# Raw-Bass pre-norm block: windowed rotary attention, top-2 routing with scatter into expert regions, a looped expert pipeline and the final combine

A Trainium2 kernel in raw Bass, reviewed for correctness before it was run.

## The reference

~~~python
import numpy as np
import jax
import jax.numpy as jnp
def _softmax(x, axis=-1):
    return jax.nn.softmax(x, axis=axis)
def _gelu(x):
    return jax.nn.gelu(x, approximate=True)
def _silu(x):
    return jax.nn.silu(x)
def _sigmoid(x):
    return jax.nn.sigmoid(x)
def _layernorm(x, axis=-1, eps=1e-05):
    m = jnp.mean(x, axis=axis, keepdims=True)
    v = jnp.var(x, axis=axis, keepdims=True)
    return (x - m) / jnp.sqrt(v + eps)
def _scatter_add(tgt, idx, src, axis=0):
    return tgt.at[idx].add(src)
def _segment_sum(src, seg, n):
    return jax.ops.segment_sum(src, seg, n)
kernel_name = 'mk_seq_preln_d1_jaxref_r8_da4def'
def setup_inputs(seed: int=0):
    np.random.seed(seed)
    _w = jnp.asarray
    def _L0_attn_setup():
        import jax, jax.numpy as jnp
        import numpy as np
        DIM = 128
        DIM_HEAD = 64
        HEADS = DIM // DIM_HEAD
        WINDOW = 32
        EPS = 1e-05
        def _rotate_half(x):
            x1, x2 = jnp.split(x, 2, axis=-1)
            return jnp.concatenate((-x2, x1), axis=-1)
        key = jax.random.key(seed)
        k0, k1, k2 = jax.random.split(key, 3)
        B, T = (2, 256)
        x = jax.random.normal(k0, (B, T, DIM), dtype=jnp.float32)
        ln_w = jnp.ones((DIM,), dtype=jnp.float32)
        ln_b = jnp.zeros((DIM,), dtype=jnp.float32)
        w_qkv = jax.random.normal(k1, (3 * DIM, DIM), dtype=jnp.float32) * (1.0 / np.sqrt(DIM))
        w_out = jax.random.normal(k2, (DIM, DIM), dtype=jnp.float32) * (1.0 / np.sqrt(DIM))
        return {'x': x, 'ln_w': ln_w, 'ln_b': ln_b, 'w_qkv': w_qkv, 'w_out': w_out}
    _L0_attn_in = _L0_attn_setup()
    def _L0_ffn_setup():
        import jax, jax.numpy as jnp
        import numpy as np
        E, H, I, K = (8, 128, 256, 2)
        B, S = (4, 256)
        key = jax.random.key(seed)
        k1, k2, k3, k4 = jax.random.split(key, 4)
        x = jax.random.normal(k1, (B, S, H), dtype=jnp.float32)
        router_w = jax.random.uniform(k2, (E, H), dtype=jnp.float32, minval=-1.0, maxval=1.0) / np.sqrt(H).astype(np.float32)
        w13 = jax.random.normal(k3, (E, H, 2 * I), dtype=jnp.float32) * 0.02
        w2 = jax.random.normal(k4, (E, I, H), dtype=jnp.float32) * 0.02
        return {'x': x, 'router_w': router_w, 'w13': w13, 'w2': w2}
    _L0_ffn_in = _L0_ffn_setup()
    _d = {'L0_attn_x': _L0_attn_in['x'], 'L0_attn_ln_w': _L0_attn_in['ln_w'], 'L0_attn_ln_b': _L0_attn_in['ln_b'], 'L0_attn_w_qkv': _L0_attn_in['w_qkv'], 'L0_attn_w_out': _L0_attn_in['w_out'], 'L0_ffn_router_w': _L0_ffn_in['router_w'], 'L0_ffn_w13': _L0_ffn_in['w13'], 'L0_ffn_w2': _L0_ffn_in['w2']}
    _x0 = _d['L0_attn_x']
    _d['L0_attn_x'] = jax.random.normal(jax.random.fold_in(jax.random.key(seed), 1), (4, 1024, 128), dtype=_x0.dtype)
    del _x0
    return _d
def reference(L0_attn_x, L0_attn_ln_w, L0_attn_ln_b, L0_attn_w_qkv, L0_attn_w_out, L0_ffn_router_w, L0_ffn_w13, L0_ffn_w2):
    def _L0_attn_ref(x, ln_w, ln_b, w_qkv, w_out):
        import jax, jax.numpy as jnp
        import numpy as np
        DIM = 128
        DIM_HEAD = 64
        HEADS = DIM // DIM_HEAD
        WINDOW = 32
        EPS = 1e-05
        def _rotate_half(x):
            x1, x2 = jnp.split(x, 2, axis=-1)
            return jnp.concatenate((-x2, x1), axis=-1)
        B, T, C = x.shape
        residual = x
        mu = jnp.mean(x, axis=-1, keepdims=True)
        var = jnp.mean(jnp.square(x - mu), axis=-1, keepdims=True)
        xn = (x - mu) * jax.lax.rsqrt(var + EPS) * ln_w + ln_b
        qkv = xn @ w_qkv.T
        q, k, v = jnp.split(qkv, 3, axis=-1)
        def to_heads(t):
            return t.reshape(B, T, HEADS, DIM_HEAD).transpose(0, 2, 1, 3)
        q, k, v = (to_heads(q), to_heads(k), to_heads(v))
        inv_freq = 1.0 / 10000.0 ** (jnp.arange(0, DIM_HEAD, 2, dtype=jnp.float32) / DIM_HEAD)
        t_pos = jnp.arange(T, dtype=jnp.float32)
        freqs = t_pos[:, None] * inv_freq[None, :]
        freqs = jnp.concatenate((freqs, freqs), axis=-1)
        cos, sin = (jnp.cos(freqs), jnp.sin(freqs))
        q = q * cos + _rotate_half(q) * sin
        k = k * cos + _rotate_half(k) * sin
        pos = jnp.arange(T)
        mask = (pos[:, None] >= pos[None, :]) & (pos[:, None] - pos[None, :] < WINDOW)
        scale = 1.0 / np.sqrt(DIM_HEAD)
        scores = jnp.einsum('bhqd,bhkd->bhqk', q, k) * scale
        scores = jnp.where(mask, scores, jnp.float32(-1e+30))
        attn = jax.nn.softmax(scores, axis=-1)
        out = jnp.einsum('bhqk,bhkd->bhqd', attn, v)
        out = out.transpose(0, 2, 1, 3).reshape(B, T, C) @ w_out.T
        return out + residual
    def _L0_ffn_ref(x, router_w, w13, w2):
        import jax, jax.numpy as jnp
        import numpy as np
        E, H, I, K = (8, 128, 256, 2)
        B, S = (4, 256)
        logits = jnp.einsum('bsh,eh->bse', x, router_w)
        probs = jax.nn.softmax(logits, axis=-1)
        weights, indices = jax.lax.top_k(probs, K)
        weights = weights / (weights.sum(axis=-1, keepdims=True) + 1e-06)
        h13 = jnp.einsum('bsh,ehi->bsei', x, w13)
        gate, up = jnp.split(h13, 2, axis=-1)
        h = jax.nn.silu(gate) * up
        y = jnp.einsum('bsei,eih->bseh', h, w2)
        y_sel = jnp.take_along_axis(y, indices[..., None], axis=2)
        return (y_sel * weights[..., None]).sum(axis=2)
    x = L0_attn_x
    x = x + _L0_attn_ref(_layernorm(x, axis=-1), L0_attn_ln_w, L0_attn_ln_b, L0_attn_w_qkv, L0_attn_w_out)
    x = x + _L0_ffn_ref(_layernorm(x, axis=-1), L0_ffn_router_w, L0_ffn_w13, L0_ffn_w2)
    return x
_drawn_inputs = setup_inputs
def setup_inputs(seed=0):
    import zlib
    import numpy as np
    out = dict(_drawn_inputs(seed))
    spreads = {'L0_attn_ln_w': (1.0, 0.2), 'L0_attn_ln_b': (0.0, 0.1)}
    factors = {'L0_ffn_router_w': 8.0, 'L0_ffn_w13': 8.0, 'L0_ffn_w2': 8.0}
    for name, (base, spread) in spreads.items():
        noise = np.random.default_rng([zlib.crc32(name.encode()), seed]).standard_normal(out[name].shape)
        drawn = base * np.exp(spread * noise) if base else spread * noise
        out[name] = jnp.asarray(drawn.astype(out[name].dtype))
    for name, factor in factors.items():
        out[name] = (out[name] * factor).astype(out[name].dtype)
    return out
~~~

## The kernel

A first version; none has passed the check yet.

The kernel runs the whole layer on one core with hand-placed semaphores and one program per engine. Attention goes through eight half-sequences in a software pipeline, with a 32-token halo for the sliding window. Each half is then routed, and its rows are scattered into per-expert DRAM regions with the destination index and weight carried in the row. A second pipeline runs 71 expert tiles of 128 rows, picking weights by a loaded register, and scatters the weighted results back for the final sum.

~~~python
import numpy as np
import concourse.bass as bass
from concourse import mybir
from contextlib import ExitStack
BATCH, SEQ, DIM = 4, 1024, 128
HEADS, HEAD, BLOCK = 2, 64, 32
EXPERTS, HIDDEN = 8, 256
P = 128
HALF = 512
TPH = HALF // P
TPB = SEQ // P
HALVES = BATCH * SEQ // HALF
TOKENS = BATCH * SEQ
REGION = TOKENS + P
MOE_TILES = 2 * TOKENS // P + EXPERTS - 1
ROW = DIM + 2
NOWHERE = 4 * TOKENS
CONSTS = 15 * 16
EPS = 1e-5
MASKED = -1e30
def program(nc, x, ln_w, ln_b, w_qkv_t, w_rot_t, w_out_t, router_t, w13, w2, cos, sin, ident_in,
            small_in, row_in, bf_in, out):
    F32, BF16, I32 = mybir.dt.float32, mybir.dt.bfloat16, mybir.dt.int32
    ACT, ALU, AX = mybir.ActivationFunctionType, mybir.AluOpType, mybir.AxisListType
    E = EXPERTS
    expert_rows = nc.dram_tensor("expert_rows", [E * REGION + P, ROW], F32).ap()
    results = nc.dram_tensor("results", [2 * TOKENS, DIM], F32).ap()
    ctx = ExitStack()
    with ctx:
        def sb(name, shape, dt=F32):
            return ctx.enter_context(nc.sbuf_tensor(name, shape, dt))
        def sem(name):
            return ctx.enter_context(nc.semaphore(name))
        ident = sb("ident", [P, P])
        ident_bf = sb("ident_bf", [P, P], BF16)
        before_bf = sb("before_bf", [P, P], BF16)
        ones_bf = sb("ones_bf", [P, P], BF16)
        mask_bf = sb("mask_bf", [P, 2, 64], BF16)
        small = sb("small", [P, 2 * E])
        rows = sb("rows", [1, E * E + MOE_TILES * E + MOE_TILES])
        lnw = sb("lnw", [P, 1])
        lnb = sb("lnb", [P, 1])
        w_qkv = sb("w_qkv", [P, 3 * DIM])
        w_rot = sb("w_rot", [P, 2 * DIM])
        w_o = sb("w_o", [P, DIM])
        w_r = sb("w_r", [P, E])
        w13_sb = sb("w13_sb", [P, E, 2 * HIDDEN])
        w2_sb = sb("w2_sb", [P, E, 2, DIM])
        cos_sb = sb("cos_sb", [P, SEQ])
        sin_sb = sb("sin_sb", [P, SEQ])
        pad_rows = sb("pad_rows", [P, ROW])
        minus_half = sb("minus_half", [P, TPB])
        x_t = sb("x_t", [P, TPB, DIM])
        stat1 = sb("stat1", [P, TPB, 6])
        mv1 = sb("mv1", [P, TPB, 2])
        co = sb("co", [P, 8, TPB])
        y_n = sb("y_n", [P, TPB, DIM])
        s_t = sb("s_t", [P, TPB, DIM])
        xn_t = sb("xn_t", [P, BLOCK + SEQ])
        q_t = sb("q_t", [P, SEQ])
        k_t = sb("k_t", [P, BLOCK + SEQ])
        rope = sb("rope", [P, 4, HALF])
        v_sb = sb("v_sb", [P, 2, 2, TPH, DIM])
        prob = sb("prob", [P, HEADS * TPH, 64])
        prob_t = sb("prob_t", [P, HEADS * TPH, 2, P])
        smax = sb("smax", [P, HEADS * TPH])
        ssum = sb("ssum", [P, HEADS * TPH])
        srec = sb("srec", [P, HEADS * TPH])
        o_sb = sb("o_sb", [P, TPH, DIM])
        o_t = sb("o_t", [P, HALF])
        x2 = sb("x2", [P, 2, TPH, DIM])
        x2_all = sb("x2_all", [P, TOKENS // P, DIM])
        stat2 = sb("stat2", [P, TPH, 6])
        mv2 = sb("mv2", [P, TPH, 2])
        ve2 = sb("ve2", [P, TPH])
        r2 = sb("r2", [P, TPH])
        rowbuf = sb("rowbuf", [P, 2, 2, TPH, ROW])
        x3_t = sb("x3_t", [P, HALF])
        slots = sb("slots", [P, 2, 2, TPH], I32)
        lg = sb("lg", [P, TPH, E])
        ex = sb("ex", [P, TPH, E])
        t8 = [sb(f"t8_{n}", [P, TPH, E]) for n in range(8)]
        t1 = [sb(f"t1_{n}", [P, TPH]) for n in range(10)]
        slot_f = sb("slot_f", [P, 2, TPH])
        chosen = sb("chosen", [P, TPH, E], BF16)
        run = sb("run", [P, E])
        tb = [sb(f"tb_{n}", [1, E]) for n in range(5)]
        tb_i = sb("tb_i", [1, 2, E], I32)
        tbe = sb("tbe", [1, E, E])
        tbj = [sb(f"tbj_{n}", [1, MOE_TILES, E]) for n in range(2)]
        tj = [sb(f"tj_{n}", [1, MOE_TILES]) for n in range(3)]
        pad_at = sb("pad_at", [1, E], I32)
        tile_row = sb("tile_row", [1, MOE_TILES], I32)
        tile_exp = sb("tile_exp", [1, MOE_TILES], I32)
        XB = 4
        xg = sb("xg", [P, XB, ROW])
        xg_t = sb("xg_t", [P, 2, P])
        gate = sb("gate", [P, 2, HIDDEN])
        hid = sb("hid", [P, 2, HIDDEN])
        hid_t = sb("hid_t", [P, 2, 2, P])
        y_sb = sb("y_sb", [P, 4, DIM])
        res = sb("res", [P, 2, TPB, 2, DIM])
        ps = ctx.enter_context(nc.psum_tensor("ps", [P, 8, 512], F32))
        names = """waited x2_free consts w_loaded x_loaded x_used ln1_var ln1_coef yn_ready s_ready xT_mm xT_ev q_mm k_mm
            q_read k_read rope_a q_ready k_ready v_mm v_ev sc_mm sc_max sc_sub sc_exp sc_sum sc_rec sc_tr o_mm
            o_norm oT_mm oT_ev ao_mm x2_ready ln2_var ln2_coef x3_ready x3T_mm x3T_ev lg_mm lg_sub
            lg_exp chosen_ready pos_mm slots_ready x2_stored0 x2_stored1 scattered ln_chain moe_chain
            pool_chain front_chain score_chain route_chain tables padded zeroed halo
            xg_loaded0 xg_loaded1 xg_loaded2 xg_loaded3 g_mm g_silu h_ready hT_mm hT_ev y_mm y_ev
            gT_mm gT_ev y_stored0 y_stored1 y_stored2 y_stored3 res_loaded0 res_loaded1
            sum_a summed out_stored chain_t pads_ready""".split()
        S = {n: sem(n) for n in names}
        x2_stored = [S["x2_stored0"], S["x2_stored1"]]
        xg_loaded = [S[f"xg_loaded{n}"] for n in range(XB)]
        y_stored = [S[f"y_stored{n}"] for n in range(4)]
        res_loaded = [S["res_loaded0"], S["res_loaded1"]]
        def wait_apart(eng, semaphore, value):
            eng.wait_ge(semaphore, value)
            eng.sem_inc(S["waited"], 1)
        class Chain:
            def __init__(self, eng, name, per_turn):
                self.eng, self.sem, self.per, self.base, self.n = eng, S[name], per_turn, 0, 0
            def turn(self, i):
                assert self.n in (0, self.per), (self.n, self.per)
                self.base, self.n = self.per * i, 0
            def link(self, ins, apart=False):
                self.n += 1
                ins.then_inc(self.sem, 1)
                (wait_apart if apart else type(self.eng).wait_ge)(self.eng, self.sem, self.base + self.n)
        def run_halves(eng, front, step):
            front(0, 0)
            with eng.Fori(0, BATCH - 1) as c:
                i = c * 2
                step(i, 0, True)
                step(i + 1, 1, True)
            step(HALVES - 2, 0, True)
            step(HALVES - 1, 1, False)
        x_h = x.rearrange("b (t p) d -> b p t d", p=P)
        res_h = results.rearrange("(b t p k) d -> b p t k d", t=TPB, p=P, k=2)
        out_h = out.rearrange("b (t p) d -> b p t d", p=P)
        block = ctx.enter_context(nc.Block())
        @block.sync
        def _(sp):
            sp.dma_start(x_t[:], x_h[0]).then_inc(S["x_loaded"], 16)
            for dst, src in ((ident, ident_in), (small, small_in), (rows, row_in), (lnw, ln_w), (lnb, ln_b),
                             (w_qkv, w_qkv_t), (w_rot, w_rot_t), (w_o, w_out_t), (w_r, router_t),
                             (cos_sb, cos), (sin_sb, sin)):
                sp.dma_start(dst[:], src).then_inc(S["consts"], 16)
            for n, dst in enumerate((ident_bf, before_bf, ones_bf)):
                sp.dma_start(dst[:], bf_in[:, n * P:(n + 1) * P]).then_inc(S["consts"], 16)
            sp.dma_start(mask_bf[:].rearrange("p a c -> p (a c)"), bf_in[:, 3 * P:4 * P]).then_inc(S["consts"], 16)
            sp.dma_start(w13_sb[:], w13.rearrange("e p n -> p e n")).then_inc(S["w_loaded"], 16)
            sp.dma_start(w2_sb[:], w2.rearrange("e (c p) n -> p e c n", p=P)).then_inc(S["w_loaded"], 16)
            def store_x2(i, h):
                sp.wait_ge(S["x2_ready"], i + 1)
                sp.dma_start(x2_all[:, bass.ds(i * TPH, TPH), :], x2[:, h]).then_inc(x2_stored[h], 16)
                sp.wait_ge(x2_stored[h], i // 2 * 16 + 16)
                sp.sem_inc(S["x2_free"], 1)
            def step(i, h, more):
                if h == 0 and not isinstance(i, int):
                    sp.wait_ge(S["x_used"], i // 2 + 1)
                    sp.dma_start(x_t[:], x_h[bass.ds(i // 2 + 1, 1)].rearrange("b p t d -> p (b t) d"))\
                        .then_inc(S["x_loaded"], 16)
                store_x2(i, h)
            run_halves(sp, lambda i, h: None, step)
            sp.wait_ge(S["tables"], 1)
            sp.wait_ge(S["pads_ready"], 3)
            sp.wait_ge(S["scattered"], HALVES * 2 * TPH * 16)
            for e in range(E):
                at = sp.value_load(pad_at[0:1, e:e + 1], min_val=e * REGION, max_val=e * REGION + TOKENS)
                sp.dma_start(expert_rows[bass.ds(at, P), :], pad_rows[:]).then_inc(S["padded"], 16)
            sp.dma_start(expert_rows[E * REGION:E * REGION + P, :], pad_rows[:]).then_inc(S["padded"], 16)
            sp.wait_ge(S["padded"], 16 * (E + 1))
            def load_rows(j, n):
                at = sp.value_load(tile_row[0:1, bass.ds(j, 1)], min_val=0, max_val=E * REGION)
                sp.dma_start(xg[:, n, :], expert_rows[bass.ds(at, P), :]).then_inc(xg_loaded[n], 16)
            for j in range(XB):
                load_rows(j, j)
            with sp.Fori(1, MOE_TILES // XB) as m:
                for n in range(XB):
                    sp.wait_ge(y_stored[n], m * 16)
                    load_rows(m * XB + n, n)
            for j in range(MOE_TILES // XB * XB, MOE_TILES):
                sp.wait_ge(y_stored[j % XB], j // XB * 16)
                load_rows(j, j % XB)
            for n in range(XB):
                sp.wait_ge(y_stored[n], 16 * len(range(n, MOE_TILES, XB)))
            for b in range(BATCH):
                if b >= 2:
                    sp.wait_ge(S["summed"], b - 1)
                sp.dma_start(res[:, b % 2], res_h[b]).then_inc(res_loaded[b % 2], 16)
                if b >= 1:
                    sp.wait_ge(S["summed"], b)
                    sp.dma_start(out_h[b - 1], x2_all[:, (b - 1) * TPB:b * TPB, :]).then_inc(S["out_stored"], 16)
            sp.wait_ge(S["summed"], BATCH)
            sp.dma_start(out_h[BATCH - 1], x2_all[:, (BATCH - 1) * TPB:, :]).then_inc(S["out_stored"], 16)
            sp.wait_ge(S["out_stored"], 16 * BATCH)
        @block.gpsimd
        def _(pool):
            pool.memset(minus_half[:], -0.5).then_inc(S["pool_chain"], 1)
            pool.memset(prob_t[:], 0.0).then_inc(S["zeroed"], 1)
            pool.memset(run[:], 0.0).then_inc(S["zeroed"], 1)
            for k in range(2):
                for h in range(2):
                    pool.iota(rowbuf[:, h, k, :, DIM:DIM + 1].bitcast(I32), pattern=[[2 * P, TPH], [0, 1]],
                              base=2 * (h * HALF) + k - 2 * SEQ, channel_multiplier=2).then_inc(S["pool_chain"], 1)
            pool.wait_ge(S["pool_chain"], 5)
            pool.memset(pad_rows[:, 0:DIM], 0.0).then_inc(S["pads_ready"], 1)
            pool.memset(pad_rows[:, DIM + 1:ROW], 0.0).then_inc(S["pads_ready"], 1)
            pool.iota(pad_rows[:, DIM:DIM + 1].bitcast(I32), pattern=[[0, 1]], base=NOWHERE,
                      channel_multiplier=0).then_inc(S["pads_ready"], 1)
            ln1 = Chain(pool, "ln_chain", 9)
            ln2 = Chain(pool, "moe_chain", 1)
            rt = Chain(pool, "chain_t", 2)
            def roots1(b):
                ln1.turn(b)
                var, mean = mv1[:, :, 1], mv1[:, :, 0]
                ve, r1, u, w, r, r12, a, bs = (co[:, n, :] for n in range(8))
                wait_apart(pool, S["ln1_var"], b + 1)
                ln1.link(pool.tensor_scalar(ve, var, EPS, None, ALU.add), apart=True)
                ln1.link(pool.tensor_tensor(r1, ve, minus_half[:], ALU.pow), apart=True)
                ln1.link(pool.tensor_tensor(u, var, r1, ALU.mult), apart=True)
                ln1.link(pool.tensor_tensor(w, u, r1, ALU.mult), apart=True)
                ln1.link(pool.tensor_scalar(u, w, EPS, None, ALU.add), apart=True)
                ln1.link(pool.tensor_tensor(r, u, minus_half[:], ALU.pow), apart=True)
                ln1.link(pool.tensor_tensor(r12, r, r1, ALU.mult), apart=True)
                ln1.link(pool.tensor_scalar(a, r1, 1.0, None, ALU.add), apart=True)
                ln1.link(pool.tensor_tensor(u, mean, r1, ALU.mult), apart=True)
                pool.tensor_scalar(bs, u, -1.0, None, ALU.mult).then_inc(S["ln1_coef"], 1)
            def step(i, h, more):
                ln2.turn(i)
                wait_apart(pool, S["ln2_var"], i + 1)
                ln2.link(pool.tensor_scalar(ve2[:], mv2[:, :, 1], EPS, None, ALU.add), apart=True)
                pool.tensor_tensor(r2[:], ve2[:], minus_half[:, 0:TPH], ALU.pow).then_inc(S["ln2_coef"], 1)
                if h == 0 and not isinstance(i, int):
                    roots1(i // 2 + 1)
                rt.turn(i)
                place = rowbuf[:, h, :, :, DIM:DIM + 1].bitcast(I32).rearrange("p k t o -> p (k t) o")
                rt.link(pool.tensor_scalar(place, place, 2.0 * SEQ, None, ALU.add), apart=True)
                wait_apart(pool, S["x3_ready"], i + 1)
                rt.link(pool.tensor_copy(rowbuf[:, h, 1, :, 0:DIM], rowbuf[:, h, 0, :, 0:DIM]), apart=True)
                wait_apart(pool, S["slots_ready"], i + 1)
                for k in range(2):
                    for t in range(TPH):
                        pool.indirect_dma_start(
                            expert_rows[:, :], bass.IndirectOffsetOnAxis(ap=slots[:, h, k, t:t + 1], axis=0),
                            rowbuf[:, h, k, t, :], None).then_inc(S["scattered"], 16)
                wait_apart(pool, S["scattered"], 2 * TPH * 16 * (i + 1))
            roots1(0)
            run_halves(pool, lambda i, h: None, step)
            def store(n):
                pool.indirect_dma_start(
                    results[:, :], bass.IndirectOffsetOnAxis(ap=xg[:, n, DIM:DIM + 1].bitcast(I32), axis=0),
                    y_sb[:, n, :], None, bounds_check=2 * TOKENS - 1, oob_is_err=False).then_inc(y_stored[n], 16)
            with pool.Fori(0, MOE_TILES // XB) as m:
                for n in range(XB):
                    wait_apart(pool, S["y_ev"], m * XB + n + 1)
                    store(n)
            for j in range(MOE_TILES // XB * XB, MOE_TILES):
                pool.wait_ge(S["y_ev"], j + 1)
                store(j % XB)
        @block.tensor
        def _(pe):
            mm, tr = pe.matmul, pe.transpose
            def project_front(i, h):
                c0 = BLOCK + h * HALF
                pe.wait_ge(S["yn_ready"], i + 1)
                for t in range(TPH):
                    last = tr(ps[:, 6, t * P:(t + 1) * P], y_n[:, h * TPH + t, :], ident[:])
                last.then_inc(S["xT_mm"], 1)
                pe.wait_ge(S["xT_ev"], i + 1)
                if not (isinstance(i, int) and i == 0):
                    pe.wait_ge(S["v_ev"], i)
                xt = xn_t[:, c0:c0 + HALF]
                mm(ps[:, 2, :], w_qkv[:, 0:DIM], xt, start=True, stop=True)
                mm(ps[:, 3, :], w_rot[:, 0:DIM], xt, start=True, stop=True).then_inc(S["q_mm"], 1)
                mm(ps[:, 4, :], w_qkv[:, DIM:2 * DIM], xt, start=True, stop=True)
                mm(ps[:, 5, :], w_rot[:, DIM:2 * DIM], xt, start=True, stop=True).then_inc(S["k_mm"], 1)
            def project_v(i, h):
                pe.wait_ge(S["q_read"], i + 1)
                for s in range(2):
                    for t in range(TPH):
                        at = (BLOCK if s == 0 else 0) + h * HALF + t * P
                        last = mm(ps[:, 2 + s, t * P:(t + 1) * P], xn_t[:, at:at + P], w_qkv[:, 2 * DIM:],
                                  start=True, stop=True)
                last.then_inc(S["v_mm"], 1)
            def scores(i, h):
                pe.wait_ge(S["q_ready"], i + 1)
                pe.wait_ge(S["k_ready"], i + 1)
                for a in range(HEADS):
                    first = 1 if h == 0 else 0
                    if first:
                        mm(ps[:, a, 0:64], ident_bf[:], mask_bf[:, 0, :], start=True, stop=True)
                    mm(ps[:, a, 64 * first:64 * TPH], ident_bf[:],
                       mask_bf[:, 1:2, :].to_broadcast([P, TPH - first, 64]), start=not first, stop=True,
                       skip_group_check=True)
                for t in range(TPH):
                    for g in range(P // BLOCK):
                        at = h * HALF + t * P + g * BLOCK
                        for a in range(HEADS):
                            last = mm(ps[g * BLOCK:(g + 1) * BLOCK, a, t * 64:(t + 1) * 64],
                                      q_t[a * HEAD:(a + 1) * HEAD, at:at + BLOCK],
                                      k_t[a * HEAD:(a + 1) * HEAD, at:at + 2 * BLOCK],
                                      start=False, stop=True, skip_group_check=True)
                last.then_inc(S["sc_mm"], 1)
            def values(i, h):
                pe.wait_ge(S["sc_tr"], i + 1)
                pe.wait_ge(S["v_ev"], i + 1)
                for t in range(TPH):
                    for a in range(HEADS):
                        o = ps[:, 6, t * P + a * HEAD:t * P + (a + 1) * HEAD]
                        mm(o, prob_t[:, a * TPH + t, 1, :], v_sb[:, h, 0, t, a * HEAD:(a + 1) * HEAD],
                           start=True, stop=False)
                        last = mm(o, prob_t[:, a * TPH + t, 0, :], v_sb[:, h, 1, t, a * HEAD:(a + 1) * HEAD],
                                  start=False, stop=True)
                last.then_inc(S["o_mm"], 1)
            def back(i, h):
                pe.wait_ge(S["o_norm"], i + 1)
                for t in range(TPH):
                    last = tr(ps[:, 7, t * P:(t + 1) * P], o_sb[:, t, :], ident[:])
                last.then_inc(S["oT_mm"], 1)
                pe.wait_ge(S["oT_ev"], i + 1)
                for t in range(TPH):
                    last = mm(ps[:, 0, t * P:(t + 1) * P], o_t[:, t * P:(t + 1) * P], w_o[:], start=True, stop=True)
                last.then_inc(S["ao_mm"], 1)
                pe.wait_ge(S["x3_ready"], i + 1)
                for t in range(TPH):
                    last = tr(ps[:, 6, t * P:(t + 1) * P], rowbuf[:, h, 0, t, 0:DIM], ident[:])
                last.then_inc(S["x3T_mm"], 1)
                pe.wait_ge(S["x3T_ev"], i + 1)
                for t in range(TPH):
                    last = mm(ps[:, 7, t * E:(t + 1) * E], x3_t[:, t * P:(t + 1) * P], w_r[:], start=True, stop=True)
                last.then_inc(S["lg_mm"], 1)
                pe.wait_ge(S["chosen_ready"], i + 1)
                ch = chosen[:].rearrange("p t e -> p (t e)")
                mm(ps[:, 7, 64:64 + TPH * E], before_bf[:], ch, start=True, stop=True, skip_group_check=True)
                for t in range(TPH - 1):
                    n = TPH - 1 - t
                    mm(ps[:, 7, 64 + (t + 1) * E:64 + TPH * E], ones_bf[:],
                       chosen[:, t:t + 1, :].to_broadcast([P, n, E]), start=False, stop=True,
                       skip_group_check=True)
                for t in range(TPH):
                    last = mm(ps[:, 7, 64 + TPH * E:64 + (TPH + 1) * E], ones_bf[:], chosen[:, t, :],
                              start=False, stop=True, skip_group_check=True)
                last.then_inc(S["pos_mm"], 1)
            def front(i, h):
                project_front(i, h)
                project_v(i, h)
            def step(i, h, more):
                if not (isinstance(i, int) and i == 0):
                    pass
                scores(i, h)
                if more:
                    project_front(i + 1, 1 - h)
                values(i, h)
                if more:
                    project_v(i + 1, 1 - h)
                back(i, h)
            pe.wait_ge(S["consts"], CONSTS)
            pe.wait_ge(S["halo"], 2)
            pe.wait_ge(S["zeroed"], 2)
            run_halves(pe, front, step)
            def rows_t(j, n, p):
                pe.wait_ge(xg_loaded[n], (j // XB + 1) * 16)
                tr(ps[:, 2 + p, 0:P], xg[:, n, 0:DIM], ident[:]).then_inc(S["gT_mm"], 1)
            def expert(j):
                return pe.value_load(tile_exp[0:1, bass.ds(j, 1)], min_val=0, max_val=E - 1)
            def hidden(j, p, e):
                pe.wait_ge(S["gT_ev"], j + 1)
                if not isinstance(j, int) or j >= 2:
                    pe.wait_ge(S["h_ready"], j - 1)
                mm(ps[:, p, :], xg_t[:, p, :], w13_sb[:, bass.ds(e, 1), :], start=True, stop=True)\
                    .then_inc(S["g_mm"], 1)
            def hidden_t(j, p):
                pe.wait_ge(S["h_ready"], j + 1)
                for c in range(2):
                    last = tr(ps[:, 4 + p, c * P:(c + 1) * P], hid[:, p, c * P:(c + 1) * P], ident[:])
                last.then_inc(S["hT_mm"], 1)
            def result(j, p, e):
                pe.wait_ge(S["hT_ev"], j + 1)
                if not isinstance(j, int) or j >= 2:
                    pe.wait_ge(S["y_ev"], j - 1)
                for c in range(2):
                    last = mm(ps[:, 6 + p, 0:DIM], hid_t[:, p, c, :], w2_sb[:, bass.ds(e, 1), c, :],
                              start=(c == 0), stop=(c == 1))
                last.then_inc(S["y_mm"], 1)
            pe.wait_ge(S["w_loaded"], 32)
            pe.wait_ge(S["tables"], 1)
            rows_t(0, 0, 0)
            rows_t(1, 1, 1)
            hidden(0, 0, expert(0))
            rows_t(2, 2, 0)
            hidden(1, 1, expert(1))
            hidden_t(0, 0)
            def tile_turn(j, n, p, loaded):
                if loaded is not None:
                    pe.wait_ge(xg_loaded[n], loaded * 16)
                    tr(ps[:, 3 - p, 0:P], xg[:, n, 0:DIM], ident[:]).then_inc(S["gT_mm"], 1)
                hidden(j, p, expert(j))
                hidden_t(j - 1, 1 - p)
                result(j - 2, p, expert(j - 2))
            def plain_turn(j):
                more = j + 1 < MOE_TILES
                tile_turn(j, (j + 1) % XB, j % 2, (j + 1) // XB + 1 if more else None)
            first = 2 + XB
            full = (MOE_TILES - first) // XB
            for j in range(2, first):
                plain_turn(j)
            with pe.Fori(0, full) as m:
                for n in range(XB):
                    tile_turn(m * XB + first + n, (first + n + 1) % XB, n % 2, m + (first + n + 1) // XB + 1)
            for j in range(first + full * XB, MOE_TILES):
                plain_turn(j)
            j = MOE_TILES
            hidden_t(j - 1, (j - 1) % 2)
            result(j - 2, j % 2, expert(j - 2))
            result(j - 1, (j - 1) % 2, expert(j - 1))
        @block.scalar
        def _(act):
            ac = act.activation
            def front_x(i, h):
                act.wait_ge(S["xT_mm"], i + 1)
                ac(xn_t[:, BLOCK + h * HALF:BLOCK + (h + 1) * HALF], ps[:, 6, :], ACT.Identity,
                   bias=lnb[:, 0:1], scale=lnw[:, 0:1]).then_inc(S["xT_ev"], 1)
            def front_v(i, h):
                act.wait_ge(S["v_mm"], i + 1)
                ac(v_sb[:, h].rearrange("p s t d -> p s (t d)"), ps[:, 2:4, :], ACT.Copy).then_inc(S["v_ev"], 1)
            def front(i, h):
                front_x(i, h)
                front_v(i, h)
            def step(i, h, more):
                if more:
                    front_x(i + 1, 1 - h)
                act.wait_ge(S["sc_sub"], i + 1)
                ac(prob[:], prob[:], ACT.Exp, scale=float(HEAD) ** -0.5).then_inc(S["sc_exp"], 1)
                if more:
                    front_v(i + 1, 1 - h)
                act.wait_ge(S["oT_mm"], i + 1)
                ac(o_t[:], ps[:, 7, :], ACT.Copy).then_inc(S["oT_ev"], 1)
                act.wait_ge(S["x3T_mm"], i + 1)
                ac(x3_t[:], ps[:, 6, :], ACT.Copy).then_inc(S["x3T_ev"], 1)
                act.wait_ge(S["lg_sub"], i + 1)
                ac(ex[:], lg[:], ACT.Exp).then_inc(S["lg_exp"], 1)
            act.wait_ge(S["consts"], CONSTS)
            run_halves(act, front, step)
            def silu(j, p):
                act.wait_ge(S["g_mm"], j + 1)
                ac(gate[:, p, :], ps[:, p, 0:HIDDEN], ACT.Silu).then_inc(S["g_silu"], 1)
            def rows_ev(j, p):
                act.wait_ge(S["gT_mm"], j + 1)
                if not isinstance(j, int) or j >= 2:
                    act.wait_ge(S["g_mm"], j - 1)
                ac(xg_t[:, p, :], ps[:, 2 + p, 0:P], ACT.Copy).then_inc(S["gT_ev"], 1)
            rows_ev(0, 0)
            rows_ev(1, 1)
            silu(0, 0)
            with act.Fori(0, (MOE_TILES - 3) // 2) as m:
                for n in range(2):
                    j = m * 2 + 2 + n
                    rows_ev(j, n)
                    silu(j - 1, 1 - n)
            for j in range(2 + (MOE_TILES - 3) // 2 * 2, MOE_TILES):
                rows_ev(j, j % 2)
                silu(j - 1, (j - 1) % 2)
            silu(MOE_TILES - 1, (MOE_TILES - 1) % 2)
        @block.vector
        def _(dve):
            tt, ts, red = dve.tensor_tensor, dve.tensor_scalar, dve.tensor_reduce
            ln1 = Chain(dve, "front_chain", 1)
            route = Chain(dve, "route_chain", 26)
            sc = Chain(dve, "score_chain", 2)
            def stats(b):
                ln1.turn(b)
                dve.wait_ge(S["x_loaded"], 16 * b + 16)
                for t in range(TPB):
                    last = dve.bn_stats(stat1[:, t, :], x_t[:, t, :])
                ln1.link(last, apart=True)
                for t in range(TPB):
                    last = dve.bn_aggr(mv1[:, t, :], stat1[:, t, :])
                last.then_inc(S["ln1_var"], 1)
            def norm(i, h):
                b1 = i // 2 + 1
                dve.wait_ge(S["ln1_coef"], b1)
                for t in range(h * TPH, (h + 1) * TPH):
                    last = ts(y_n[:, t, :], x_t[:, t, :], mv1[:, t, 0:1], co[:, 5, t:t + 1], ALU.subtract, ALU.mult)
                last.then_inc(S["yn_ready"], 1)
                for t in range(h * TPH, (h + 1) * TPH):
                    last = ts(s_t[:, t, :], x_t[:, t, :], co[:, 6, t:t + 1], co[:, 7, t:t + 1], ALU.mult, ALU.add)
                if h == 1:
                    last.then_inc(S["x_used"], 1)
                    dve.wait_ge(S["x_used"], b1)
            def rotate(i, h):
                at = slice(h * HALF, (h + 1) * HALF)
                dve.wait_ge(S["q_mm"], i + 1)
                tt(rope[:, 0, :], ps[:, 2, :], cos_sb[:, at], ALU.mult)
                tt(rope[:, 1, :], ps[:, 3, :], sin_sb[:, at], ALU.mult).then_inc(S["q_read"], 1)
                dve.wait_ge(S["k_mm"], i + 1)
                tt(rope[:, 2, :], ps[:, 4, :], cos_sb[:, at], ALU.mult)
                tt(rope[:, 3, :], ps[:, 5, :], sin_sb[:, at], ALU.mult).then_inc(S["k_read"], 1)
                dve.wait_ge(S["q_read"], i + 1)
                tt(q_t[:, at], rope[:, 0, :], rope[:, 1, :], ALU.add).then_inc(S["q_ready"], 1)
                dve.wait_ge(S["k_read"], i + 1)
                tt(k_t[:, BLOCK + h * HALF:BLOCK + (h + 1) * HALF], rope[:, 2, :], rope[:, 3, :],
                   ALU.add).then_inc(S["k_ready"], 1)
            def softmax_a(i, h):
                sc.turn(i)
                s = ps[:, 0:2, 0:TPH * 64].rearrange("p a (t k) -> p a t k", k=64)
                dve.wait_ge(S["sc_mm"], i + 1)
                sc.link(red(smax[:], s, AX.X, ALU.max))
                for a in range(HEADS):
                    last = tt(prob[:, a * TPH:(a + 1) * TPH, :],
                              ps[:, a, 0:TPH * 64].rearrange("p (t k) -> p t k", k=64),
                              smax[:, a * TPH:(a + 1) * TPH].unsqueeze(2).to_broadcast([P, TPH, 64]), ALU.subtract)
                last.then_inc(S["sc_sub"], 1)
            def softmax_b(i, h):
                dve.wait_ge(S["sc_exp"], i + 1)
                for g in range(P // BLOCK):
                    q = slice(g * BLOCK, (g + 1) * BLOCK)
                    last = dve.transpose(prob_t[q, :, :, q].rearrange("p n s q -> p (n s) q"),
                                         prob[q].rearrange("p n (s k) -> p (n s) k", k=BLOCK))
                last.then_inc(S["sc_tr"], 1)
                sc.link(red(ssum[:], prob[:], AX.X, ALU.add))
                dve.reciprocal(srec[:], ssum[:]).then_inc(S["sc_rec"], 1)
            def attended(i, h):
                dve.wait_ge(S["o_mm"], i + 1)
                dve.wait_ge(S["sc_rec"], i + 1)
                tt(o_sb[:].rearrange("p t (a d) -> p t a d", d=HEAD),
                   ps[:, 6, :].rearrange("p (t a d) -> p t a d", a=HEADS, d=HEAD),
                   srec[:].rearrange("p (a t) -> p t a", t=TPH).unsqueeze(3).to_broadcast([P, TPH, HEADS, HEAD]),
                   ALU.mult).then_inc(S["o_norm"], 1)
            def second_norm(i, h):
                dve.wait_ge(S["ao_mm"], i + 1)
                dve.wait_ge(S["x2_free"], i + 1)
                tt(x2[:, h].rearrange("p t d -> p (t d)"), ps[:, 0, :],
                   s_t[:, h * TPH:(h + 1) * TPH, :].rearrange("p t d -> p (t d)"), ALU.add)\
                    .then_inc(S["x2_ready"], 1)
                dve.wait_ge(S["x2_ready"], i + 1)
                for t in range(TPH):
                    last = dve.bn_stats(stat2[:, t, :], x2[:, h, t, :])
                route.turn(i)
                route.link(last, apart=True)
                for t in range(TPH):
                    last = dve.bn_aggr(mv2[:, t, :], stat2[:, t, :])
                last.then_inc(S["ln2_var"], 1)
                dve.wait_ge(S["ln2_coef"], i + 1)
                for t in range(TPH):
                    last = ts(rowbuf[:, h, 0, t, 0:DIM], x2[:, h, t, :], mv2[:, t, 0:1], r2[:, t:t + 1],
                              ALU.subtract, ALU.mult)
                last.then_inc(S["x3_ready"], 1)
            def routing(i, h):
                lk = route.link
                per_e = lambda a: a.unsqueeze(2).to_broadcast([P, TPH, E])
                rank = small[:, 0:E].unsqueeze(1).to_broadcast([P, TPH, E])
                logit = ps[:, 7, 0:TPH * E].rearrange("p (t e) -> p t e", e=E)
                dve.wait_ge(S["lg_mm"], i + 1)
                lk(red(t1[0][:], logit, AX.X, ALU.max))
                tt(lg[:], logit, per_e(t1[0][:]), ALU.subtract).then_inc(S["lg_sub"], 1)
                dve.wait_ge(S["lg_exp"], i + 1)
                def pick(val, best, same, key, top, choice):
                    lk(red(best[:], val, AX.X, ALU.max))
                    lk(tt(same[:], val, per_e(best[:]), ALU.is_equal))
                    lk(tt(key[:], same[:], rank, ALU.mult))
                    lk(red(top[:], key[:], AX.X, ALU.max))
                    lk(tt(choice[:], key[:], per_e(top[:]), ALU.is_equal))
                first, second = t8[2], t8[5]
                pick(ex[:], t1[1], t8[0], t8[1], t1[2], first)
                lk(dve.scalar_tensor_tensor(out=t8[6][:], in0=first[:], scalar=-4.0, in1=ex[:],
                                            op0=ALU.mult, op1=ALU.add))
                pick(t8[6][:], t1[3], t8[3], t8[4], t1[4], second)
                tt(chosen[:], first[:], second[:], ALU.add).then_inc(S["chosen_ready"], 1)
                lk(red(t1[5][:], ex[:], AX.X, ALU.add))
                lk(dve.scalar_tensor_tensor(out=t1[6][:], in0=t1[5][:], scalar=1e-6, in1=t1[1][:],
                                            op0=ALU.mult, op1=ALU.add))
                lk(tt(t1[7][:], t1[6][:], t1[3][:], ALU.add))
                lk(dve.reciprocal(t1[8][:], t1[7][:]))
                for k, best in ((0, t1[1]), (1, t1[3])):
                    lk(tt(rowbuf[:, h, k, :, DIM + 1], best[:], t1[8][:], ALU.mult))
                lk(tt(t8[7][:, 0, :], run[:], small[:, E:2 * E], ALU.add))
                dve.wait_ge(S["pos_mm"], i + 1)
                lk(tt(t8[0][:], ps[:, 7, 64:64 + TPH * E].rearrange("p (t e) -> p t e", e=E),
                      t8[7][:, 0:1, :].to_broadcast([P, TPH, E]), ALU.add))
                lk(tt(run[:], ps[:, 7, 64 + TPH * E:64 + (TPH + 1) * E], run[:], ALU.add))
                for k, choice in ((0, first), (1, second)):
                    lk(tt(t8[1 + 2 * k][:], t8[0][:], choice[:], ALU.mult))
                    lk(red(slot_f[:, k, :], t8[1 + 2 * k][:], AX.X, ALU.add))
                dve.tensor_copy(slots[:, h], slot_f[:]).then_inc(S["slots_ready"], 1)
            def step(i, h, more):
                if more:
                    norm(i + 1, 1 - h)
                softmax_a(i, h)
                softmax_b(i, h)
                if more:
                    rotate(i + 1, 1 - h)
                attended(i, h)
                second_norm(i, h)
                if h == 0 and not isinstance(i, int):
                    stats(i // 2 + 1)
                routing(i, h)
            def front(i, h):
                norm(i, h)
                rotate(i, h)
            dve.sem_inc(S["x2_free"], 2)
            dve.memset(xn_t[:, 0:BLOCK], 0.0).then_inc(S["halo"], 1)
            dve.memset(k_t[:, 0:BLOCK], 0.0).then_inc(S["halo"], 1)
            stats(0)
            dve.wait_ge(S["consts"], CONSTS)
            dve.wait_ge(S["zeroed"], 2)
            run_halves(dve, front, step)
            ct = Chain(dve, "sum_a", 13)
            ct.turn(0)
            lk = ct.link
            le = rows[0:1, 0:E * E].rearrange("o (e f) -> o e f", f=E)
            jj = rows[0:1, E * E:E * E + MOE_TILES * E].rearrange("o (j e) -> o j e", e=E)
            j128 = rows[0:1, E * E + MOE_TILES * E:]
            lk(tt(tb[0][:], run[0:1, :], small[0:1, E:2 * E], ALU.add))
            lk(dve.tensor_copy(pad_at[:], tb[0][:]))
            lk(ts(tb_i[:, 0, :], run[0:1, :], float(P - 1), None, ALU.add))
            lk(ts(tb_i[:, 1, :], tb_i[:, 0, :], 7, None, ALU.arith_shift_right))
            lk(dve.tensor_copy(tb[1][:], tb_i[:, 1, :]))
            lk(tt(tbe[:], le, tb[1][:].unsqueeze(1).to_broadcast([1, E, E]), ALU.mult))
            lk(red(tb[2][:], tbe[:], AX.X, ALU.add))
            lk(ts(tb[3][:], tb[1][:], -float(P), float(REGION), ALU.mult, ALU.add))
            lk(tt(tbj[0][:], tb[2][:].unsqueeze(1).to_broadcast([1, MOE_TILES, E]), jj, ALU.is_le))
            lk(tt(tbj[1][:], tbj[0][:], tb[3][:].unsqueeze(1).to_broadcast([1, MOE_TILES, E]), ALU.mult))
            lk(red(tj[0][:], tbj[1][:], AX.X, ALU.add))
            lk(tt(tj[1][:], tj[0][:], j128, ALU.add))
            dve.tensor_scalar(tile_row[:], tj[1][:], float(E * REGION), None, ALU.min)
            lk(red(tj[2][:], tbj[0][:], AX.X, ALU.add))
            dve.tensor_scalar(tile_exp[:], tj[2][:], float(E - 1), None, ALU.min).then_inc(S["tables"], 1)
            def gated(j, p):
                dve.wait_ge(S["g_silu"], j + 1)
                if not isinstance(j, int) or j >= 2:
                    dve.wait_ge(S["hT_mm"], j - 1)
                tt(hid[:, p, :], ps[:, p, HIDDEN:2 * HIDDEN], gate[:, p, :], ALU.mult).then_inc(S["h_ready"], 1)
            def hidden_ev(j, p):
                dve.wait_ge(S["hT_mm"], j + 1)
                if not isinstance(j, int) or j >= 2:
                    dve.wait_ge(S["y_mm"], j - 1)
                dve.tensor_copy(hid_t[:, p].rearrange("p c q -> p (c q)"), ps[:, 4 + p, 0:2 * P])\
                    .then_inc(S["hT_ev"], 1)
            def result_ev(j, p, n, turn):
                dve.wait_ge(S["y_mm"], j + 1)
                if not isinstance(j, int) or j >= XB:
                    dve.wait_ge(y_stored[n], turn * 16)
                ts(y_sb[:, n, :], ps[:, 6 + p, 0:DIM], xg[:, n, DIM + 1:ROW], None, ALU.mult).then_inc(S["y_ev"], 1)
            def turn(j):
                gated(j, j % 2)
                if j >= 1:
                    hidden_ev(j - 1, (j - 1) % 2)
                if j >= 2:
                    result_ev(j - 2, j % 2, (j - 2) % XB, (j - 2) // XB)
            first = 2 + XB
            for j in range(first):
                turn(j)
            full = (MOE_TILES - first) // XB
            with dve.Fori(0, full) as m:
                for n in range(XB):
                    j = m * XB + first + n
                    gated(j, n % 2)
                    hidden_ev(j - 1, 1 - n % 2)
                    result_ev(j - 2, n % 2, n, m + 1)
            for j in range(first + full * XB, MOE_TILES):
                turn(j)
            j = MOE_TILES
            hidden_ev(j - 1, (j - 1) % 2)
            result_ev(j - 2, j % 2, (j - 2) % XB, (j - 2) // XB)
            result_ev(j - 1, (j - 1) % 2, (j - 1) % XB, (j - 1) // XB)
            dve.wait_ge(x2_stored[0], 16 * (HALVES // 2))
            dve.wait_ge(x2_stored[1], 16 * (HALVES // 2))
            for b in range(BATCH):
                dve.wait_ge(res_loaded[b % 2], 16 * (b // 2 + 1))
                tile = x2_all[:, b * TPB:(b + 1) * TPB, :]
                tt(tile, tile, res[:, b % 2, :, 0, :], ALU.add).then_inc(S["pads_ready"], 1)
                dve.wait_ge(S["pads_ready"], 3 + b + 1)
                tt(tile, tile, res[:, b % 2, :, 1, :], ALU.add).then_inc(S["summed"], 1)
def _tables():
    import ml_dtypes
    bf = ml_dtypes.bfloat16
    inv = (1.0 / np.float32(10000.0) ** (np.arange(0, HEAD, 2, dtype=np.float32) / np.float32(HEAD))).astype(np.float32)
    angle = (np.arange(SEQ, dtype=np.float32)[None, :] * inv[:, None]).astype(np.float32)
    cos = np.tile(np.cos(angle), (4, 1)).astype(np.float32)
    sin = np.sin(angle).astype(np.float32)
    sin = np.tile(np.concatenate([-sin, sin]), (2, 1)).astype(np.float32)
    k, m = np.arange(P)[:, None], np.arange(P)[None, :]
    q, key = np.arange(P)[:, None], np.arange(64)[None, :] - BLOCK
    dist = q % BLOCK - key
    seen = (dist >= 0) & (dist < BLOCK)
    start = seen & ((q >= BLOCK) | (key >= 0))
    mask = np.concatenate([np.where(s, 0.0, MASKED) for s in (start, seen)], axis=1)
    bfs = np.concatenate([k == m, k < m, np.ones((P, P)), mask], axis=1).astype(bf)
    e = np.arange(EXPERTS)
    small = np.tile(np.concatenate([EXPERTS - e, e * REGION]).astype(np.float32), (P, 1))
    j = np.arange(MOE_TILES)
    row = np.concatenate([(e[None, :] <= e[:, None]).ravel(), np.repeat(j, EXPERTS), j * P]).astype(np.float32)
    return {"cos": cos, "sin": sin, "ident": (k == m).astype(np.float32), "small": small,
            "row": row[None, :], "bfs": bfs}
def kernel(L0_attn_x, L0_attn_ln_w, L0_attn_ln_b, L0_attn_w_qkv, L0_attn_w_out, L0_ffn_router_w,
           L0_ffn_w13, L0_ffn_w2):
    import concourse.bacc as bacc
    from concourse.bass_utils import run_bass_kernel_spmd
    qkv_t = np.asarray(L0_attn_w_qkv).T
    swap = np.arange(2 * DIM).reshape(-1, 2, HEAD // 2)[:, ::-1].ravel()
    arrays = {
        "x": L0_attn_x, "ln_w": np.asarray(L0_attn_ln_w)[:, None], "ln_b": np.asarray(L0_attn_ln_b)[:, None],
        "w_qkv_t": qkv_t, "w_rot_t": qkv_t[:, swap], "w_out_t": np.asarray(L0_attn_w_out).T,
        "router_t": np.asarray(L0_ffn_router_w).T, "w13": L0_ffn_w13, "w2": L0_ffn_w2, **_tables(),
    }
    arrays = {n: np.ascontiguousarray(a) for n, a in arrays.items()}
    nc = bacc.Bacc("TRN2", target_bir_lowering=False, num_devices=1)
    args = [nc.dram_tensor(f"in_{n}", a.shape, mybir.dt.from_np(a.dtype), kind="ExternalInput").ap()
            for n, a in arrays.items()]
    args.append(nc.dram_tensor("out", (BATCH, SEQ, DIM), mybir.dt.float32, kind="ExternalOutput").ap())
    program(nc, *args)
    r = run_bass_kernel_spmd(nc, [{f"in_{n}": a for n, a in arrays.items()}], core_ids=[0])
    return r.results[0]["out"]
~~~

## The check

The check is the build for the chip, then a run in the instruction-level simulator with its race detector on. The run must end, and the outputs must be finite and agree with the reference within bounds. The ways it can end:

A. it passes
B. a data race: two accesses to the same memory (SBUF, PSUM or DRAM) that nothing orders, a PSUM bank conflict among them
C. a semaphore race: a wait that different increments can meet, or an increment or clear that is not ordered with a wait and can change what the wait sees
D. deadlock or hang: instructions wait on each other for ever, whether the build finds the cycle, the simulator stops, or the run times out
E. NaN or inf turns up in an output or on the way
F. wrong values: finite, but they differ from the reference by more than the check allows
G. a read of memory that was never written or still holds another tile's data, or an access out of bounds
H. the build refuses the kernel: no space, an operand or instruction that the hardware rules do not allow, or a check of the builder such as low-precision accumulation
I. the chip stops the program with an error

## The review, before the run

**PSUM banks, phase 1.**
- Banks 0/1: scores(i+1) follows back(i), which waited `x3_ready`, so the softmax and `second_norm` reads are over.
- Banks 2/3: `project_v` waits `q_read`; the next `project_front` waits `v_ev`.
- Banks 4/5: scores(i) waits `k_ready` before `project_front(i+1)`.
- Bank 6 passes xT, o, x3T through `xT_ev`, `o_norm`, `x3T_ev`.
- Bank 7 passes oT, logits, positions through `oT_ev`, `chosen_ready`, and then the next `o_norm`.

Every pair of engines on a bank is ordered.

**Written bits.** Two places use `start=False` on columns their group never started: the later mask columns when h=0, and the totals in columns 96:104 of bank 7. The Trainium skill's PSUM page says a starting matmul clears the bits of the whole 2 KiB bank over the quadrants it writes. The preceding M=128 start therefore covers both. The two score heads use different row groups but different banks.

**Phase 2.**
- Bank p: `hidden(j)` waits `h_ready >= j-1`, so tile j-2 is consumed.
- Banks 2/3 are protected by `gT_ev`, banks 4/5 by `hT_ev`, banks 6/7 by `y_ev`.
- `xg_t`, `gate`, `hid` and `hid_t` each have a matching wait two tiles back.
- `xg[n]` is reloaded only after `y_stored[n]`, which follows every reader.

**Loop counts.** There are 71 tiles.
- PE and DVE run 2..5 (DVE 0..5), then 16×4 (6..69), then 70.
- ACT's loop covers 2..69, then 70.
- Pool stores 17×4+3; SP loads 4+16×4+3.
- In the PE loop, `m + (first + n + 1) // XB + 1` equals (j+1)//4+1. `result_ev` with turn m+1 matches tile 4m+4+n.

**Chains.** Links counted: route 1+25=26, pool LN 9, tables 13, score 2, all matching `per_turn`. `CONSTS` is 11+3+1=15 loads.

**Same-engine dependences on DVE.** The skill's VectorE page says that the DRAIN does not make a same-engine read after write safe and that a semaphore removes the stale read.
- `x2` has the `x2_ready` wait; rope has `q_read`/`k_read`.
- `s_t` for h=1 has `x_used`. For h=0 a later self-wait covers it: the score chain, or `q_read` in the prologue.
- `tile_row` has no increment, but `tables` is on a later DVE instruction.

**Semaphores.** `x2_free` starts at 2 and grows by one per finished store, against waits of i+1. `pads_ready` is shared: Pool gives 3, and DVE adds only after `res_loaded`, which follows SP's wait for 3. DMAs sharing a semaphore are waited for at their total: `scattered` 128 per step, `padded` 144.

**Deadlock.** norm(2c+2) needs roots1(c+1). That needs stats(c+1) in DVE step 2c, before that step's routing, and the x load there waits only on norm(2c+1). PE turn j needs the load of j+1, so the store of j-3, which PE turn j-1 produces. No cycle found.

**Rowbuf.** Pool writes column 128 and DVE writes 0:128 of the k=0 rows and column 129, unordered but on disjoint bytes; Pool's copy into 0:128 of the k=1 rows waits `x3_ready`. Reuse two steps later is safe: `ln2_coef` comes after Pool's wait on `scattered`.

**Indices and initialisation.** Slots are unique per expert. Pads cover run..run+127, within the 4224-row region. Idle tiles go to the padded row block at E*REGION. Pad index 16384 exceeds 8191 and is dropped; all 8192 result rows are written. `prob_t` and both halos are zeroed and waited for. SBUF use is about 165 KB per partition.

**Numerics.** Both norms, the residual x + LN(x), rotary signs, window mask, tie-breaking and the 1e-6·sum weight term match the reference. The arithmetic is fp32; bf16 holds only the mask and 0/1 values.

**Least trust.** Eight indirect scatters to `expert_rows`, and up to four to `results`, are in flight with no order between them. They touch disjoint rows, so they are safe if the detector uses real addresses. Also unproven is the builder's acceptance of `red(smax[:], s, ...)`, whose output is [P,8] for a [P,2,4,64] input.

A 58%, B 13%, C 5%, D 4%, E 2%, F 7%, G 2%, H 8%, I 1%.

Forecast: A

## The result

The version passed the check.

## Why

One passing run is shown, with no earlier try and no ablation. It says that no fault showed in that run. Which line carries each place is read from the code, and every slip below is not run.

**Mask plus scores in banks 0 and 1.** For h=0 the mask goes in with two matmuls. Only the first, on columns 0:64, has `start=True`. The second has `start=not first`.
- By the Trainium skill's PSUM page, the first start clears the written bits of the whole bank over all four quadrants. The second therefore overwrites columns 64:256 and sets their bits, and the `start=False` score products then add onto the mask.
- With `start=True` on the second, the bits of columns 0:64 would be cleared again. The first tile's scores would overwrite their mask and give wrong values.
- The totals in columns 96:104 of bank 7 rest on the same rule, through the start of the `before_bf` matmul.

**Four row buffers in the expert loop.** PE turn j first transposes tile j+1, whose slot last held tile j-3. SP reloads it after `sp.wait_ge(y_stored[n], m * 16)`. That store needs `result(j-3)`, which ended PE turn j-1, so there is no cycle. Fetching tile j+2 in turn j would need the store of j-2, while `result(j - 2, ...)` stands later in that same turn. PE would wait for ever.

**Pool and DVE around the two norms.** In an even step inside the loop, DVE runs `second_norm`, which waits for `ln2_coef`, and then `stats`. Pool raises `ln2_coef` first and calls `roots1(i // 2 + 1)`, which waits for `ln1_var`, after it. With `roots1` placed first, Pool would wait for `stats` while DVE waited in `second_norm`, and the kernel would hang.

**`x2` and `rowbuf`.** `dve.sem_inc(S["x2_free"], 2)` plus one per finished store, against a wait for i+1, means that step i runs after i-1 stores. The last user of that half, step i-2, is then stored. Starting at 3 would let DVE overwrite a half still being copied. `rowbuf` and `slots` are read by eight scatters per step. Pool ends the step with `wait_apart(pool, S["scattered"], 2 * TPH * 16 * (i + 1))`, and DVE rewrites `rowbuf` only after a later `ln2_coef`. Without that wait, Pool's in-place add on `place` two steps later could meet a scatter still reading the column.

**DRAM rows.** `before_bf` (k < m), the `ones_bf` sums over earlier tiles and `run` give each chosen token its own slot, so the scatters in flight to `expert_rows` touch disjoint rows; those to `results` go by the index carried in column 128, which differs for every token and choice. Pads are stored after `scattered` reaches 8·128 = 1024, and loads begin after `padded` reaches 9·16 = 144. The pad index 16384 exceeds `bounds_check=2 * TOKENS - 1` = 8191 and is dropped. The partial tiles bound the count: floor((8192 + 8·127)/128) = 71, which is `MOE_TILES`.

**Same-engine reads.** On Pool each arithmetic step that a later Pool instruction reads is a `link` on a semaphore, and the start-up writes that Pool itself reads are waited for through `pool_chain`. On DVE most are; the rest use waits such as `q_read`, `x2_ready` and `x_used`.

**Not settled.** The run does not show on what ground the detector let the concurrent scatters pass, how close the outputs came to the bounds, or which of these waits are redundant. It covers one set of inputs, and the expert loads are known only at run time.

## On a chip

The Trainium skill's PSUM page reports that two TensorE writes from different row tiles of one tiling mode into one bank and quadrant raise an error on silicon at four or more columns and give silently wrong sums at one or two. The two heads use different row tiles and, by the code, different banks, but how the full-height mask matmul and the half-height score matmuls behave back to back on a chip is not run. The run does not cover the chip's dropping of out-of-range scatter rows or its accuracy for Exp, Silu and `pow`.

## The review in hindsight

The forecast was right. What decided it was counting instead of trusting names: 71 tiles on every engine, 26 links in the route chain, the load of j+1 traced to the store of j-3, and the two `start=False` groups traced to the bank-wide clear.

Both places given the least trust held. The review noted that the scatters touch disjoint rows; for `expert_rows` this follows from `before_bf`, `ones_bf` and `run`, and for `results` from the index carried in the row. What stayed open was the detector. The [P,8] output of `red(smax[:], s, AX.X, ALU.max)` for a [P,2,4,64] input was accepted by the builder.

One step was too short. The review says the x load "waits only on norm(2c+1)". SP is one in-order stream, so from the second trip on that load also stands behind `store_x2` of the previous step, with its waits for `x2_ready` and `x2_stored`. This is harmless, because neither wait depends on anything later than that previous step. A deadlock argument still has to include it.

## What to carry to other kernels

In a hand-synchronised pipeline, take each buffer's reload, find the instruction that frees it, and check that every step leading to it stands, on its own in-order engine, before anything that waits for the reload; a prefetch one tile too deep closes a cycle. For matmuls without a start flag, name the earlier start whose bank-wide clear they rely on, and check that no later start in that bank and quadrant comes before the last accumulation. Count increments against waits with real numbers at the first trip, a middle trip and the tail.
